# A change to a kernel

A Trainium2 kernel in raw Bass. Each change is traced through the code before it is run; then its result is given, and at the end why.

## The inputs

From the reference program:

~~~python
kernel_name = 'mk_decoder_preln_d1_seqx_r4_db1b48'
~~~

The reference program's inputs, by name, type and shape:

~~~text
x: float32 [4, 1024, 256]
ctx_1024: float32 [4, 77, 256]
L0_attn_Wq: float32 [256, 256]
L0_attn_Wk: float32 [256, 256]
L0_attn_Wv: float32 [256, 256]
L0_attn_Wo: float32 [256, 256]
L0_ffn_W_exp: float32 [256, 1024]
L0_ffn_b_exp: float32 [1024]
L0_ffn_up_weights: float32 [10, 512, 2, 2]
L0_ffn_up_bias: float32 [1024]
L0_ffn_down_weights: float32 [10, 512, 2, 2]
L0_ffn_W_con: float32 [1024, 256]
L0_ffn_b_con: float32 [256]
L0_ffn_down_bias: float32 [256]
~~~

## The kernel

This version passes the check below. Parts that the changes do not touch are left out, as marked.

~~~python
from contextlib import ExitStack
import concourse.bass as bass
from concourse import mybir
F32 = mybir.dt.float32
BF16 = mybir.dt.bfloat16
ALU = mybir.AluOpType
ACT = mybir.ActivationFunctionType
AX = mybir.AxisListType
P = 128
B, L, D = 4, 1024, 256
NH, HD = 16, 16
S = 77
HID = 1024
KD = D // P
TT = L // P
HALF = 512
# ... lines 17 to 35 stand in the diff
    return [(g, qc, kt) for g in range(NG) for qc in range(L // HALF) for kt in range((qc + 1) * HALF // P)]
def norm_units(kind, b, before=()):
    stats = [("stats", kind, b, i) for i in range(TT // 2)]
# ... lines 39 to 49 stand in the diff
    def back(b, before=()):
        halves = [[("turn_s", b, 2 * h), ("turn_s", b, 2 * h + 1), ("dist", b, h)] for h in range(2)]
# ... lines 52 to 82 stand in the diff
    steps = attention_steps()
    NS = len(steps)
    diag = [n for n, (g, qc, kt) in enumerate(steps) if kt * P >= qc * HALF]
    last_of = [n for n, (g, qc, kt) in enumerate(steps) if (kt + 1) * P == (qc + 1) * HALF]
# ... lines 87 to 91 left out
    plan = make_plan()
    item_of = {u: k for k, u in enumerate(u for u in plan if u[0] in ITEM_KINDS)}
    norm_of = {u[1:3]: k for k, u in enumerate(u for u in plan if u[0] == "variance")}
    def ready(*unit):
        return item_of[unit] + 1
    def made(*unit):
        return item_of[unit] // 2 + 1
    def bank(*unit):
# ... lines 100 to 106 stand in the diff
        return dram[b, 0:W_BLK * (T + 1) * CB].rearrange("(w t c) -> t w c", w=W_BLK, t=T + 1)[0:S]
    with ExitStack() as ctx:
        def sb(name, shape, dt=F32):
            return ctx.enter_context(nc.sbuf_tensor(name, shape, dt))
        def sem(name):
            return ctx.enter_context(nc.semaphore(name))
        X = sb("X", [P, B, TT, D])
        CTX = sb("CTX", [S, B, D])
        CTXT = sb("CTXT", [P, B, KD, S])
# ... lines 116 to 162 stand in the diff
        V1 = view(TT * NH * 32).rearrange("p (t h e) -> p t h e", t=TT, h=NH)
        A = view(A_PAIRS * 2 * HALF).rearrange("p (u j q) -> p u j q", u=A_PAIRS, j=2)
        ONT = view(2 * L).rearrange("p (g t) -> p g t", g=2)
        TR = view(HALF).rearrange("p (t e) -> p t e", e=32)
        BIAS2 = TR.rearrange("p t e -> p (t e)")[:, 0:D]
        TB = view(2 * HALF).rearrange("p (q t e) -> p q t e", q=2, e=32)
# ... lines 169 to 186 stand in the diff
        QUADS = MATRIX.rearrange("p m k -> p (m k)")[0:64, 0:4 * 2 * LOW * HT].rearrange("p (k u s m) -> p k u s m", k=4, u=2, s=LOW)
        PICK = W1R.rearrange("p m d -> p (m d)")[:, 0:4 * LOW * 2 * HT].rearrange("p (i u s v m) -> p i u s v m", i=2, u=2, s=LOW, v=2)
        BIT = W1R.rearrange("p m d -> p (m d)")[:, 512:512 + 2 * LOW].rearrange("p (x s) -> p x s", x=2)
        WIDEN = W1R.rearrange("p m d -> p (m d)")[0:64, 640:640 + LOW * P].rearrange("p (s q) -> p s q", s=LOW)
# ... lines 191 to 195 left out
        psW = ctx.enter_context(nc.psum_tensor("psW", [P, 2, HALF], F32))
# ... lines 197 to 203 left out
        s_ready = sem("s_ready")
        s_free = [sem("s_free_even"), sem("s_free_odd")]
# ... lines 206 to 210 left out
        s_split = sem("s_split")
# ... lines 212 to 221 left out
        s_dist_out = [sem(f"s_dist_out{b}") for b in range(B)]
        s_zero = sem("s_zero")
        s_dsk0 = sem("s_dsk0")
        s_kind = sem("s_kind")
        s_upto = sem("s_upto")
        s_path = sem("s_path")
        s_dsk_in = [sem("s_dsk_even"), sem("s_dsk_odd")]
        s_pre = sem("s_pre")
# ... lines 230 to 236 stand in the diff
        s_widen = sem("s_widen")
        s_choose = sem("s_choose")
        s_part = sem("s_part")
        s_pair = sem("s_pair")
# ... lines 241 to 255 left out
        def weight(u, st, o, i, r):
# ... lines 257 to 265 left out
        def _(sp):
# ... lines 267 to 278 left out
            def parts_out(b, m):
                for i in range(2):
                    sp.wait_ge(s_split, b * 8 + 4 * m + 2 * i + 2)
                    dst = qk_dram[b, i].rearrange("c (m p) t -> m p c t", m=2)[m]
                    sp.dma_start(dst, QP[:, m, i]).then_inc(s_parts_out, 16)
                sp.wait_ge(s_parts_out, b * 64 + 32 * (m + 1))
            def stack_in(b, g):
                if b * NG + g >= 2:
                    sp.wait_ge(s_qk, (b * NG + g - 1) * 2 * NS // NG)
                for slot in range(len(Q_PART)):
                    rows = slice(slot * HD, (slot + 1) * HD)
                    for i, (dst, part) in enumerate(((QST, Q_PART), (KST, K_PART))):
                        src = qk_dram[b, i, part[slot]].rearrange("(g j d) t -> g d j t", g=NG, j=GH)[g]
                        sp.dma_start(dst[rows, g % 2], src).then_inc(s_stack[g % 2], 16)
            def dist_out(b):
                sp.wait_ge(s_dn, b * 2 + 2)
                if b == 0:
                    sp.wait_ge(s_zero, 16 * B)
                wide = (W_BLK - 1) * CB
                sp.dma_start(by_row(dist_dram, b)[:, 0:W_BLK - 1], BACK[b][3][0:S, 0:wide].rearrange("p (w c) -> p w c", w=W_BLK - 1)
                             ).then_inc(s_dist_out[b], 16)
                sp.dma_start(by_row(dist_dram, b)[:, W_BLK - 1, 0:TAIL], BACK[b][3][0:S, wide:L]).then_inc(s_dist_out[b], 16)
            for u, w in enumerate((up_w, down_w)):
                sp.dma_start(W2E.rearrange("p m d -> p (m d)")[u * LOW * HT:(u + 1) * LOW * HT, 0:256],
                             w[0:LOW].rearrange("s (m q) o i -> (s m) (q o i)", m=HT)).then_inc(s_coef_in, 16)
                sp.dma_start(W2E.rearrange("p m d -> p (m d)")[12 * u:12 * (u + 1), 256:768],
                             w[LOW:N_STAGE].rearrange("s (r p) o i -> (s r) (p o i)", p=P)).then_inc(s_coef_in, 16)
                sp.dma_start(ROWB[HT * u:HT * (u + 1)], (b_exp, up_b)[u].rearrange("(m p) -> m p", p=P)).then_inc(s_coef_in, 16)
# ... lines 307 to 335 stand in the diff
        @block.gpsimd
        def _(pool):
            n_const = [0]
            def const(ins):
                ins.then_inc(s_const, 1)
                n_const[0] += 1
            const(pool.memset(IDENT[:], 0.0))
            const(pool.memset(ONES[:], 1.0))
# ... lines 344 to 353 stand in the diff
                                         base=L, pattern=[[-1, CB + 1]], channel_multiplier=-CB))
                pool.wait_ge(s_const, n_const[0])
                const(pool.affine_select(out=CORNER[:], in_=CORNER[:], compare_op=ALU.not_equal, fill=0.0,
                                         base=-32 * b, pattern=[[0, 1]], channel_multiplier=1))
            assert n_const[0] == N_CONST
            for b in range(1, B):
                pool.wait_ge(s_x_in[b - 1], 16)
                pool.dma_start(X[:, b], x[b].rearrange("(t p) d -> p t d", p=P)).then_inc(s_x_in[b], 16)
            for st in range(LOW):
                pool.tensor_copy(WIDEN[:, st].rearrange("p (h x l) -> p h x l", x=2, l=1 << st),
                                 IDENT[0:64, 0:64].rearrange("p (h l) -> p h l", l=1 << st).unsqueeze(2).to_broadcast(
                                     [64, 64 >> st, 2, 1 << st])).then_inc(s_widen, 1)
            def choose(n):
                _, g, k, _ = chains[n]
                st = LOW - 1 - k if g == 0 else k
# ... lines 369 to 385 left out
            for u in plan:
# ... lines 387 to 396 left out
                elif kind == "bias":
                    for n in range(LOW - 1, LOW + 1):
                        choose(n)
                elif kind == "w1" and u[1] == 3:
# ... lines 401 to 429 stand in the diff
                kind = u[0]
                if kind == "variance":
                    act.wait_ge(s_var, norm_of[u[1:]] + 1)
                    nc.scalar.activation(SD[:], VE[:], ACT.Sqrt).then_inc(s_sd, 1)
                elif kind == "qk":
                    _, b, i = u
                    m, s, h = i // 4, (i // 2) % 2, i % 2
                    if i == 0 and b >= 2:
                        act.wait_ge(s_dist_out[b - 2], 32)
                    act.wait_ge(s_ready, ready(*u))
                    nc.scalar.activation(QP[:, m, s, 0, h * HALF:(h + 1) * HALF], psW[:, bank(*u)], ACT.Copy,
                                         scale=0.25 if s == 0 else 1.0).then_inc(s_part1, 1)
                elif kind == "scores":
                    _, b, n, a = u
# ... lines 444 to 449 left out
                elif kind == "turn_s":
                    _, b, i = u
                    h, k = i // 2, i % 2
                    act.wait_ge(s_free[bank(*u)], made(*u))
                    SNT, SQT = BACK[b][0:2]
                    nc.scalar.activation(SQT[:, k, h * HALF:(h + 1) * HALF], SNT[:, k, h * HALF:(h + 1) * HALF],
# ... lines 456 to 461 stand in the diff
                                         ACT.Sqrt).then_inc(s_dn, 1)
                elif kind == "up" and u[1] % 2 == 0:
                    m = u[1]
                    act.wait_ge(s_ready, ready(*u))
                    nc.scalar.activation(W1R[:, m], psW[:, bank(*u), 0:DC], ACT.Copy, scale=weight(0, LOW, 0, 0, m // 2)).then_inc(s_part, 1)
                    nc.scalar.activation(W1R[:, m + 1], psW[:, bank(*u), 0:DC], ACT.Copy, scale=weight(0, LOW, 1, 0, m // 2)
                                         ).then_inc(s_free[bank(*u)], 1)
                elif kind == "mix":
                    _, g, st, r = u
                    a, c = pair(st, r)
                    old, new = HOME[g, st]
                    if (g, st) == (1, N_STAGE - 1):
                        act.wait_ge(s_wcon_in, 16)
                        act.wait_ge(s_ready, ready("chain", 1, LOW - 1, 1))
                    else:
                        before = (st - 1 if g == 0 else st + 1)
                        act.wait_ge(s_pair, mixed(g, before, HT // 2 - 1))
                    for o, d in enumerate((a, c)):
                        ins = nc.scalar.activation(new[:, d, 0:DC if g == 0 else D], old[:, a, 0:DC if g == 0 else D], ACT.Copy,
                                                   scale=weight(g, st, o, 0, r))
                    ins.then_inc(s_part, 1)
# ... lines 483 to 490 stand in the diff
                    nc.scalar.activation(HGE[:, h, m], psS[:, (n % 4) // 2, n % 2], ACT.Gelu,
                                         bias=BEFF[:, m:m + 1]).then_inc(s_gelu, 1)
        @block.vector
        def _(dve):
# ... lines 495 to 507 left out
            def heads_out(b, n):
# ... lines 509 to 512 left out
                dve.wait_ge(s_av, b * NS + n + 1)
# ... lines 514 to 519 left out
                vec(nc.vector.tensor_tensor(out=TB[:, qc, :, HD * (g % 2):HD * (g % 2 + 1)], in0=TR[:, :, 0:HD],
                                            in1=ZT[:].unsqueeze(2).to_broadcast([P, HALF // 32, HD]), op=ALU.mult))
                settled()
# ... lines 523 to 588 stand in the diff
                    dve.wait_ge(s_ready, ready(*u))
                    got, freed = psW[:, bank(*u)], s_free[bank(*u)]
                if kind == "context":
# ... lines 592 to 601 left out
                elif kind == "stats":
                    _, what, b, i = u
# ... lines 604 to 607 left out
                    if what == "ffn":
                        dve.wait_ge(s_free[bank("along", b, i)], made("along", b, i))
# ... lines 610 to 612 left out
                elif kind == "variance":
# ... lines 614 to 618 left out
                    nc.vector.tensor_scalar(VE[:], MV[:, :, 1], LN_EPS, None, ALU.add).then_inc(s_var, 1)
                elif kind == "rstd":
                    dve.wait_ge(s_sd, norm_of[u[1:]] + 1)
                    vec(nc.vector.reciprocal(RS[:], SD[:]))
                    settled()
# ... lines 624 to 631 stand in the diff
                    _, b, i = u
                    h, k = i // 2, i % 2
                    if kind == "turn_s" and i == 0 and b + 1 < B:
                        dve.wait_ge(s_parts_out, 64 * (b + 2))
                    dst = {"turn_x": XNT, "turn_s": BACK[b][0], "turn_f": XFT[b % 2]}[kind]
                    nc.vector.tensor_copy(dst[:, k, h * HALF:(h + 1) * HALF], got).then_inc(freed, 1)
                elif kind == "qk":
                    _, b, i = u
                    m, s, h = i // 4, (i // 2) % 2, i % 2
                    if i == 0 and b >= 2:
                        dve.wait_ge(s_dist_out[b - 2], 32)
                    part = [QP[:, m, s, c, h * HALF:(h + 1) * HALF] for c in range(PARTS)]
                    dve.wait_ge(s_part1, b * 8 + i + 1)
                    if b or i:
                        dve.wait_ge(s_split, b * 8 + i)
# ... lines 647 to 652 left out
                elif kind == "value":
                    _, b, i = u
# ... lines 655 to 661 left out
                elif kind in ("wo", "along"):
                    _, b, i = u
# ... lines 664 to 666 left out
                elif kind == "dist":
                    _, b, h = u
# ... lines 669 to 699 left out
                elif kind == "chain":
                    _, g, k, v = u
                    st, n = (LOW - 1 - k if g == 0 else k), 1 << k
# ... lines 703 to 706 left out
                    src = got[:, 0:nv * HT * n].rearrange("p (v m n) -> p v m n", v=nv, m=HT)
# ... lines 708 to 711 left out
                elif kind == "up":
                    if u[1] % 2:
                        m = u[1]
                        dve.wait_ge(s_part, mixed(0, LOW, m // 2))
                        dve.wait_ge(s_free[bank("up", m - 1)], made("up", m - 1))
                        nc.vector.scalar_tensor_tensor(out=W1R[:, m - 1], in0=got[:, 0:DC], scalar=weight(0, LOW, 0, 1, m // 2),
                                                       in1=W1R[:, m - 1], op0=ALU.mult, op1=ALU.add).then_inc(s_pair, 1)
                        nc.vector.scalar_tensor_tensor(out=W1R[:, m], in0=got[:, 0:DC], scalar=weight(0, LOW, 1, 1, m // 2),
                                                       in1=W1R[:, m], op0=ALU.mult, op1=ALU.add).then_inc(freed, 1)
                elif kind == "mix":
                    _, g, st, r = u
                    a, c = pair(st, r)
                    old, new = HOME[g, st]
                    cols = slice(0, DC if g == 0 else D)
                    dve.wait_ge(s_part, mixed(g, st, r))
                    for o, d in enumerate((a, c)):
                        ins = nc.vector.scalar_tensor_tensor(out=new[:, d, cols], in0=old[:, c, cols], scalar=weight(g, st, o, 1, r),
                                                             in1=new[:, d, cols], op0=ALU.mult, op1=ALU.add)
                    ins.then_inc(s_pair, 1)
                elif kind == "down":
                    nc.vector.tensor_copy(W2E[:, 2 * u[1]:2 * u[1] + 2, 0:D], got.rearrange("p (m d) -> p m d", m=2)).then_inc(freed, 1)
                elif kind == "bias":
# ... lines 734 to 744 stand in the diff
                    _, b, i = u
                    if i == 0:
                        if b:
                            for k in range(2):
                                dve.wait_ge(s_free[bank("out", b - 1, TT // 2 - 1 - k)], made("out", b - 1, TT // 2 - 1 - k))
# ... lines 750 to 752 left out
                    if b or i >= 2:
                        dve.wait_ge(s_out[i % 2], 16 * (b * TT // 4 + i // 2))
# ... lines 755 to 757 left out
        def _(pe):
            pe.wait_ge(s_const, N_CONST)
            pe.wait_ge(s_ones, 1)
            we = WE.rearrange("p u j q -> p (u j q)")[:, 0:KD * HID].rearrange("p (k h) -> p k h", k=KD)
            def scores(b, n, a):
# ... lines 763 to 773 left out
            def products(b, n):
# ... lines 775 to 790 left out
            for u in plan:
                kind = u[0]
                if kind in ITEM_KINDS:
                    if item_of[u] >= 2:
                        pe.wait_ge(s_free[bank(*u)], item_of[u] // 2)
                    W = psW[:, bank(*u)]
# ... lines 797 to 801 left out
                elif kind == "w_exp":
                    if u[1] == 0:
                        pe.wait_ge(s_we_in, 16)
                    for r in range(2):
                        for k in range(KD):
                            o = r * D + k * P
                            ins = nc.tensor.transpose(W[:, o:o + P], we[:, k, (2 * u[1] + r) * P:(2 * u[1] + r + 1) * P], IDENT[:])
                elif kind in ("turn_x", "turn_s", "turn_f"):
                    _, b, i = u
# ... lines 811 to 819 stand in the diff
                    if i == 0:
                        pe.wait_ge(s_free[bank("turn_x", b, 3)], made("turn_x", b, 3))
                        if b == 0:
# ... lines 823 to 826 left out
                elif kind == "value":
                    _, b, i = u
# ... lines 829 to 837 left out
                elif kind == "wo":
                    _, b, i = u
# ... lines 840 to 845 left out
                elif kind == "dist":
                    _, b, h = u
# ... lines 848 to 870 left out
                elif kind == "chain":
                    _, g, k, v = u
                    st, n = (LOW - 1 - k if g == 0 else k), 1 << k
# ... lines 874 to 884 left out
                elif kind == "down":
                    if u[1] == 0:
                        pe.wait_ge(s_pair, mixed(1, LOW, HT // 2 - 1))
                        for w in range(2):
                            pe.wait_ge(s_free[bank("chain", 1, LOW - 1, w)], made("chain", 1, LOW - 1, w))
# ... lines 890 to 898 left out
                elif kind == "along":
                    _, b, i = u
                    if i == 0:
# ... lines 902 to 908 stand in the diff
                    n = h * HT + m
                    if m == 0:
                        pe.wait_ge(s_free[bank("turn_f", b, 2 * h + 1)], made("turn_f", b, 2 * h + 1))
# ... lines 912 to 917 left out
                elif kind == "out":
                    _, b, i = u
                    h = i // 2
                    pe.wait_ge(s_gelu, b * 2 * HT + (h + 1) * HT)
                    for j in range(2):
                        c = (2 * (i % 2) + j) * P
                        for m in range(HT):
                            ins = nc.tensor.matmul(W[:, j * D:(j + 1) * D], HGE[:, h, m, c:c + P], W2E[:, m, 0:D],
# ... lines 926 to 933 stand in the diff
        'L0_ffn_up_weights', 'L0_ffn_up_bias', 'L0_ffn_down_weights', 'L0_ffn_W_con', 'L0_ffn_b_con', 'L0_ffn_down_bias']
def kernel(**inputs):
    import numpy as np
# ... lines 937 to 940 left out
    for name in _INS:
        a = np.ascontiguousarray(inputs[name])
        arrays[f"in_{name}"] = a
        args.append(nc.dram_tensor(f"in_{name}", a.shape, mybir.dt.from_np(a.dtype), kind="ExternalInput").ap())
    args.append(nc.dram_tensor("out_0", (B, L, D), F32, kind="ExternalOutput").ap())
# ... lines 946 to 948 left out
~~~

## The check

Each version is built for the chip and then run in the instruction-level simulator with its race detector on. The run must end, and the outputs must be finite and agree with the reference within bounds. A version can fail by a data race, a semaphore race, a deadlock, NaN or inf, wrong values, a read of memory that it has not written, or a refusal by the build. The simulator fills memory that was never written with NaN and refuses most reads of bytes that still belong to an earlier tile.

## Change 1, to the kernel above

~~~diff
--- before.py
+++ after.py
@@ -17,19 +17,21 @@
 HT = HID // P
 NG = 4
 GH = NH // NG
+LEAD, SLACK, LAST = 12, 4, 9
 PARTS = 3
 Q_PART = [0, 0, 0, 1, 1, 2]
 K_PART = [0, 1, 2, 0, 1, 0]
 STACK = len(Q_PART) * HD
 LN_EPS, Z_EPS = 1e-5, 1e-5
-W_BLK = 24
+W_BLK = 28
 CB = -(-L // W_BLK)
 TAIL = L - (W_BLK - 1) * CB
 T = S + W_BLK - 1
 BIG = 1e30
 N_STAGE, LOW = 10, 7
 DC = D + 1
-CH, GRP, RING = 25, 10, 20
+CH, GRP, RING = 13, 8, 16
+PAIR, LANES = 2, 64
 A_PAIRS = 5
 FILL = -(-W_BLK * (T + 1) * CB // P)
 def attention_steps():
@@ -39,11 +41,16 @@
     if before:
         stats = list(before[:2]) + sum(([s, u] for s, u in zip(stats, before[2:])), []) + stats[len(before) - 2:]
     return stats + [("variance", kind, b), ("rstd", kind, b)] + [("normal", kind, b, i) for i in range(TT // 2)]
-def spread(parts, fill):
-    plan = []
+def woven(parts, fill, weight=None):
+    weight = weight or [1] * len(parts)
+    out, done = [], 0
     for n, units in enumerate(parts):
-        plan += units + fill[n * len(fill) // len(parts):(n + 1) * len(fill) // len(parts)]
-    return plan
+        upto = len(fill) * sum(weight[:n + 1]) // sum(weight)
+        out.append(units + fill[done:upto])
+        done = upto
+    return out
+def flat(parts):
+    return [u for units in parts for u in units]
 def make_plan():
     ns = len(attention_steps())
     front = lambda b: norm_units("x", b) + [("turn_x", b, i) for i in range(4)] + [("qk", b, i) for i in range(8)]
@@ -52,31 +59,39 @@
         return norm_units("student", b, before) + sum(halves, [])
     values = lambda b: [("value", b, i) for i in range(TT // 2)]
     both = lambda b: [("scores", b, 0, a) for a in range(2)]
-    warp = [("warp_start",)] + [("forward", t) for t in range(T)] + [("moves",)] + [("backward", t) for t in reversed(range(T))]
+    wo = lambda b: [("wo", b, i) for i in range(TT // 2)]
+    warp = lambda w: ([("warp_start", w)] + [("forward", w, t) for t in range(T)] + [("moves", w)]
+                      + [("backward", w, t) for t in reversed(range(T))])
+    paths = lambda w: [("path", PAIR * w + i) for i in range(PAIR)]
     ready = lambda b: (norm_units("ffn", b, [("along", b, i) for i in range(TT // 2)])
                        + [("turn_f", b, i) for i in range(4)])
     chain = lambda u: [("chain", u, k, 0) for k in range(1, LOW)] + [("chain", u, LOW - 1, 1)]
     pairs = lambda u, st: [("mix", u, st, r) for r in range(HT // 2)]
-    blend = [[("coef", i) for i in range(3)] + chain(0) + [("up", m) for m in range(HT)],
-             pairs(0, 8) + pairs(0, 9) + [("bias",)] + [("w1", i) for i in range(4)] + chain(1),
-             pairs(1, 9) + pairs(1, 8) + pairs(1, 7) + [("down", i) for i in range(HT // 2)], []]
+    up = [("coef", i) for i in range(3)] + chain(0) + [("up", m) for m in range(HT)] + pairs(0, 8) + pairs(0, 9) + [("bias",)]
+    down = ([("w1", i) for i in range(4)] + chain(1) + pairs(1, 9) + pairs(1, 8) + pairs(1, 7)
+            + [("down", i) for i in range(HT // 2)])
+    def steps_of(b):
+        return [([("scores", b, n + 1, 0)] if n + 1 < ns else []) + ([("products", b, n - 1)] if n else [])
+                + ([("scores", b, n + 1, 1)] if n + 1 < ns else []) for n in range(ns)] + [[("products", b, ns - 1)]]
+    hidden = lambda b, h: [("hidden", b, h, m) for m in range(HT)]
+    outs = lambda b, h: [("out", b, 2 * h + i) for i in range(TT // 4)]
+    singles = lambda units: [[u] for u in units]
     plan = front(0) + [("w_exp", i) for i in range(4)] + values(0) + both(0)
-    for b in range(B):
-        steps = [([("scores", b, n + 1, 0)] if n + 1 < ns else []) + ([("products", b, n - 1)] if n else [])
-                 + ([("scores", b, n + 1, 1)] if n + 1 < ns else []) for n in range(ns)] + [[("products", b, ns - 1)]]
-        last = b + 1 == B
-        fill = back(b - 1) if b else [("context", i) for i in range(B)]
-        fill += blend[b] + ([] if last else front(b + 1))
-        plan += steps[0] + spread(steps[1:-3], fill) + sum(steps[-3:], [])
-        if not last:
-            plan += values(b + 1) + both(b + 1)
-        wo = [("wo", b, i) for i in range(TT // 2)]
-        plan += back(b, wo) if last else wo
-    plan += warp + ready(0)
-    for b in range(B):
-        plan += [("hidden", b, 0, m) for m in range(HT)]
-        plan += spread([[("hidden", b, 1, m)] for m in range(HT)], ready(b + 1) if b + 1 < B else [])
-        plan += [("out", b, i) for i in range(TT // 2)]
+    for b, fill in ((0, [("context", i) for i in range(B)] + up + front(1)), (1, back(0) + down + front(2))):
+        steps = steps_of(b)
+        plan += steps[0] + flat(woven(steps[1:-3], fill)) + flat(steps[-3:]) + values(b + 1) + both(b + 1) + wo(b)
+    steps = steps_of(2)
+    third = woven(steps[:LEAD], back(1)) + woven(steps[LEAD:-3], front(3)) + steps[-3:] + [values(3) + both(3) + wo(2)]
+    steps = steps_of(3)
+    fourth = woven(steps[:-LAST], back(2))
+    plan += flat(third[:LEAD + SLACK]) + flat(woven(third[LEAD + SLACK:] + fourth, warp(0))) + paths(0)
+    plan += flat(steps[-LAST:-4]) + flat(woven(steps[-4:], ready(0)))
+    plan += wo(3)[:2] + flat(woven(singles(back(3, wo(3))[2:]), hidden(0, 0)))
+    rest = [hidden(0, 1), ready(1), outs(0, 0) + outs(0, 1), hidden(1, 0) + hidden(1, 1), outs(1, 0) + outs(1, 1)]
+    pieces = woven(singles(rest[0]), rest[1]) + singles(rest[2] + rest[3] + rest[4])
+    plan += flat(woven(pieces, warp(1), [4 if piece[0][0] == "out" else 1 for piece in pieces])) + paths(1) + ready(2)
+    for b in (2, 3):
+        plan += hidden(b, 0) + flat(woven(singles(hidden(b, 1)), ready(3) if b == 2 else [])) + outs(b, 0) + outs(b, 1)
     return plan
 ITEM_KINDS = ("context", "w_exp", "turn_x", "qk", "value", "wo", "turn_s", "dist", "coef", "chain", "up", "w1", "down", "along", "turn_f", "out")
 def layer(nc, x, ctx_in, Wq, Wk, Wv, Wo, W_exp, b_exp, up_w, up_b, down_w, W_con, b_con, down_b, out):
@@ -100,7 +115,7 @@
         return item_of[unit] % 2
     qk_dram = nc.dram_tensor("qk_parts", (B, 2, PARTS, D, L), BF16, kind="Internal").ap()
     dist_dram = nc.dram_tensor("dist", (B, P * FILL), F32, kind="Internal").ap()
-    path_dram = nc.dram_tensor("path", (B, P * FILL), BF16, kind="Internal").ap()
+    path_dram = nc.dram_tensor("path", (B, P * FILL), F32, kind="Internal").ap()
     def by_step(dram, b):
         return dram[b, 0:W_BLK * T * CB].rearrange("(w t c) -> w t c", w=W_BLK, t=T)
     def by_row(dram, b):
@@ -116,47 +131,63 @@
         AA = sb("AA", [S, B])
         IDENT = sb("IDENT", [P, P])
         ONES = sb("ONES", [P, S])
-        WQKV = sb("WQKV", [P, KD, 3 * D])
         WOP = sb("WOP", [P, 2, D])
         BIAS = sb("BIAS", [P, D])
         BEFF = sb("BEFF", [P, HT])
         ZT = sb("ZT", [P, HALF // 32])
         MIXA = sb("MIXA", [P, 8, DC])
-        MATRIX = sb("MATRIX", [P, HT, P])
-        W1R = sb("W1R", [P, 8, DC])
+        FOLD = sb("FOLD", [P, 8 * DC + HT * P + 2 * LOW * 2 * HT + 2 * 4 * 3 * 4 + 2 * HT])
         W2E = sb("W2E", [P, HT, DC])
-        COEFL = sb("COEFL", [P, 2, LOW, 2, HT])
-        COEFH = sb("COEFH", [P, 2 * 4 * 3 * 4 + 2 * HT])
+        MORE = sb("MORE", [P, 2 * CH * CB])
         STATS = sb("STATS", [P, TT, 6])
         MV = sb("MV", [P, TT, 2])
         VE = sb("VE", [P, TT])
         SD = sb("SD", [P, TT])
         RS = sb("RS", [P, TT])
-        CORNER = sb("CORNER", [P, 1])
-        START = sb("START", [P, CB + 1])
+        CORNER = sb("CORNER", [LANES, 1])
+        START = sb("START", [LANES, CB + 1])
+        FIRST = sb("FIRST", [LANES, CB + 1], BF16)
         XX = sb("XX", [P, TT * D + KD * L])
         XN = XX[:, 0:TT * D].rearrange("p (t d) -> p t d", t=TT)
         XNT = XX[:, TT * D:TT * D + KD * L].rearrange("p (k t) -> p k t", k=KD)
         ARENA = sb("ARENA", [P, ARENA_WORDS])
         at = [0]
-        def view(words, dt=F32):
-            a = ARENA[:, at[0]:at[0] + words]
+        def view(words, dt=F32, of=None):
+            of = ARENA if of is None else of
+            a = of[:, at[0]:at[0] + words]
             at[0] += words
-            assert at[0] <= ARENA_WORDS, at[0]
+            assert at[0] <= of.shape[1], at[0]
             return a if dt == F32 else a.bitcast(dt)
+        W1R = view(8 * DC, of=FOLD).rearrange("p (m d) -> p m d", d=DC)
+        MATRIX = view(HT * P, of=FOLD).rearrange("p (m k) -> p m k", m=HT)
+        COEFL = view(2 * LOW * 2 * HT, of=FOLD).rearrange("p (u s v m) -> p u s v m", u=2, s=LOW, v=2)
+        COEFH = view(2 * 4 * 3 * 4 + 2 * HT, of=FOLD)
+        at[0] = 0
+        KIND = view(T * CB // 2, BF16, FOLD)[0:LANES].rearrange("p (t c) -> p t c", t=T)
+        forwards = at[0]
+        ROWS = view((RING + 1) * (CB + 1), of=FOLD)[0:LANES].rearrange("p (t c) -> p t c", t=RING + 1)
+        MINS = view(RING * CB, of=FOLD)[0:LANES].rearrange("p (t c) -> p t c", t=RING)
+        LEFT = view(GRP * CB // 2, BF16, FOLD)[0:LANES].rearrange("p (t c) -> p t c", t=GRP)
+        at[0] = forwards
+        REACH = view(RING * (CB + 1) // 2, BF16, FOLD)[0:LANES].rearrange("p (t c) -> p t c", t=RING)
+        TWO = view(RING * CB // 2, BF16, FOLD)[0:LANES].rearrange("p (t c) -> p t c", t=RING)
+        UPTO = view(GRP * CB // 2, BF16, FOLD)[0:LANES].rearrange("p (t c) -> p t c", t=GRP)
+        at[0] = 0
+        DSK = view(2 * CH * CB, of=MORE)[0:LANES].rearrange("p (u t c) -> p u t c", u=2, t=CH)
+        at[0] = 0
+        MARK = view(2 * GRP * CB, of=MORE)[0:LANES].rearrange("p (u t c) -> p u t c", u=2, t=GRP)
+        at[0] = 0
         def view_back():
             return (view(KD * L).rearrange("p (k t) -> p k t", k=KD), view(KD * L).rearrange("p (k t) -> p k t", k=KD),
                     view(L), view(L))
         QP = view(2 * 2 * PARTS * L // 2, BF16).rearrange("p (m s c t) -> p m s c t", m=2, s=2, c=PARTS)
         at[0] = 0
-        BACK = [view_back()] * (B - 1)
+        BACK = [view_back()] * B
         R1 = view(HALF)
+        WQKV = view(KD * 3 * D).rearrange("p (k n) -> p k n", k=KD)
         operands = at[0]
-        at[0] = 0
-        DSK = view(2 * CH * CB).rearrange("p (u t c) -> p u t c", u=2, t=CH)
-        KIND = view(T * CB // 2, BF16).rearrange("p (t c) -> p t c", t=T)
-        REACH = XX[:, 0:(T + 1) * (CB + 1) // 2].bitcast(BF16).rearrange("p (t c) -> p t c", t=T + 1)
-        TWO = XX[:, (T + 1) * (CB + 1) // 2:(T + 1) * (CB + 1) // 2 + RING * CB // 2].bitcast(BF16).rearrange("p (t c) -> p t c", t=RING)
+        at[0] -= HALF + KD * 3 * D
+        PT = view(PAIR * L)[0:S].rearrange("p (b t) -> p b t", b=PAIR)
         at[0] = operands
         QST = view(2 * GH * L // 2, BF16).rearrange("p (u j t) -> p u j t", u=2, j=GH)
         KST = view(2 * GH * L // 2, BF16).rearrange("p (u j t) -> p u j t", u=2, j=GH)
@@ -169,18 +200,10 @@
         ZERO = TB.rearrange("p q t e -> p (q t e)")[:, 0:FILL]
         WE = A
         at[0] = operands
-        BACK = BACK + [view_back()]
-        XN_LAST = view(TT * D).rearrange("p (t d) -> p t d", t=TT)
-        ROWS = view((RING + 1) * (CB + 1)).rearrange("p (t c) -> p t c", t=RING + 1)
-        MINS = view(RING * CB).rearrange("p (t c) -> p t c", t=RING)
-        LEFT = view(GRP * CB // 2, BF16).rearrange("p (t c) -> p t c", t=GRP)
-        UPTO = LEFT
-        at[0] = operands
         HGE = view(2 * HT * HALF).rearrange("p (u m t) -> p u m t", u=2, m=HT)
         OUTB = view(2 * 2 * D).rearrange("p (u t d) -> p u t d", u=2, t=2)
         XFT = [XNT, view(KD * L).rearrange("p (k t) -> p k t", k=KD)]
         XB = view(TT * D).rearrange("p (t d) -> p t d", t=TT)
-        PT = view(B * L)[0:S].rearrange("p (b t) -> p b t", b=B)
         RAWL = W2E.rearrange("p m d -> p (m d)")[0:2 * LOW * HT, 0:256].rearrange("p (q k) -> p k q", k=4)
         RAWH = W2E.rearrange("p m d -> p (m d)")[0:24, 256:768].rearrange("p (q k) -> p k q", k=4)
         ROWB = W2E.rearrange("p m d -> p (m d)")[0:2 * HT, 768:768 + P]
@@ -230,7 +253,7 @@
         s_row = sem("s_row")
         s_enter = sem("s_enter")
         s_reach = sem("s_reach")
-        s_path_out = [sem(f"s_path_out{b}") for b in range(B)]
+        s_path_out = [[sem(f"s_path_out{b}_{i}") for i in range(2)] for b in range(B)]
         s_pt_in = [sem(f"s_pt_in{b}") for b in range(B)]
         s_coef_in = sem("s_coef_in")
         s_wcon_in = sem("s_wcon_in")
@@ -307,29 +330,69 @@
             sp.wait_ge(s_const, N_CONST)
             for b in range(B):
                 sp.dma_start(dist_dram[b].rearrange("(p n) -> p n", p=P), ZERO).then_inc(s_zero, 16)
-            parts_out(0, 0)
-            stack_in(0, 0)
-            stack_in(0, 1)
-            parts_out(0, 1)
-            for b in range(B):
-                stack_in(b, 2)
-                if 0 < b < B - 1:
-                    dist_out(b - 1)
-                stack_in(b, 3)
-                if b == B - 1:
-                    dist_out(b - 1)
-                if b + 1 < B:
-                    for m in range(2):
-                        parts_out(b + 1, m)
-                        stack_in(b + 1, m)
-            dist_out(B - 1)
-            for t0, t1 in ((T // 2, T), (0, T // 2)):
-                sp.wait_ge(s_path, (T - t0) // GRP)
-                for b in range(B):
-                    sp.dma_start(by_step(path_dram, b)[:, t0:t1], KIND[32 * b:32 * b + W_BLK, t0:t1]).then_inc(s_path_out[b], 16)
-            for b in range(B):
-                for i in range(TT // 2):
-                    sp.wait_ge(s_free[bank("out", b, i)], made("out", b, i))
+            def path_out(w, g):
+                n = T // GRP - 1 - g
+                sp.wait_ge(s_path, w * T // GRP + n + 1)
+                for i in range(PAIR):
+                    b = PAIR * w + i
+                    sp.dma_start(by_step(path_dram, b)[:, g * GRP:(g + 1) * GRP], MARK[32 * i:32 * i + W_BLK, n % 2]
+                                 ).then_inc(s_path_out[b][n % 2], 16)
+            def path_in(b):
+                if b < PAIR:
+                    sp.wait_ge(s_ready, ready("value", B - 1, TT // 2 - 1))
+                    sp.wait_ge(s_split, 8 * B)
+                else:
+                    sp.wait_ge(s_ready, ready("along", b - PAIR, TT // 2 - 1))
+                for i in range(2):
+                    sp.wait_ge(s_path_out[b][i], 16 * ((T // GRP + 1 - i) // 2))
+                wide = (W_BLK - 1) * CB
+                sp.dma_start(PT[:, b % PAIR, 0:wide].rearrange("p (w c) -> p w c", w=W_BLK - 1), by_row(path_dram, b)[:, 0:W_BLK - 1]
+                             ).then_inc(s_pt_in[b], 16)
+                sp.dma_start(PT[:, b % PAIR, wide:L], by_row(path_dram, b)[:, W_BLK - 1, 0:TAIL]).then_inc(s_pt_in[b], 16)
+            def distances(w, k):
+                if k < 2:
+                    for i in range(PAIR):
+                        sp.wait_ge(s_dist_out[PAIR * w + i], 32)
+                        if w:
+                            for j in range(2):
+                                sp.wait_ge(s_path_out[i][j], 16 * ((T // GRP + 1 - j) // 2))
+                    if w == 0:
+                        sp.wait_ge(s_dsk0, 1)
+                else:
+                    sp.wait_ge(s_row, w * (T + 1) + (k - 1) * CH + 1)
+                for i in range(PAIR):
+                    sp.dma_start(DSK[32 * i:32 * i + W_BLK, k % 2], by_step(dist_dram, PAIR * w + i)[:, k * CH:(k + 1) * CH]
+                                 ).then_inc(s_dsk_in[k % 2], 16)
+            place = {u: k for k, u in enumerate(plan)}
+            early = [max(place["qk", b, 3], place["scores", b - 1, 3 * NS // NG, 0]) if b else 0 for b in range(B)]
+            late = [max(place["qk", b, 7], place["scores", b - 1, NS - 1, 1]) if b else 0 for b in range(B)]
+            for at_unit, u in enumerate(plan):
+                kind = u[0]
+                if kind == "qk" and u[2] % 4 == 3:
+                    parts_out(u[1], u[2] // 4)
+                    if u[1:] == (0, 3):
+                        stack_in(0, 0)
+                        stack_in(0, 1)
+                if at_unit in early[1:]:
+                    stack_in(early.index(at_unit), 0)
+                if at_unit in late[1:]:
+                    stack_in(late.index(at_unit), 1)
+                if kind == "scores" and u[3] == 0 and u[2] in (NS // NG, 2 * NS // NG):
+                    stack_in(u[1], u[2] * NG // NS + 1)
+                elif kind == "dist" and u[2] == 1:
+                    dist_out(u[1])
+                elif kind == "warp_start":
+                    for k in range(2):
+                        distances(u[1], k)
+                elif kind == "forward" and u[2] % CH == 0 and u[2] and u[2] + CH < T:
+                    distances(u[1], u[2] // CH + 1)
+                elif kind == "backward" and u[2] % GRP == 0:
+                    path_out(u[1], u[2] // GRP)
+                elif kind == "path":
+                    path_in(u[1])
+                elif kind == "out":
+                    _, b, i = u
+                    sp.wait_ge(s_free[bank(*u)], made(*u))
                     sp.dma_start(out[b].rearrange("(t p) d -> p t d", p=P)[:, 2 * i:2 * i + 2], OUTB[:, i % 2]).then_inc(s_out[i % 2], 16)
             for i in range(2):
                 sp.wait_ge(s_out[i], 16 * B * TT // 4)
@@ -344,10 +407,11 @@
             const(pool.memset(START[:], 1.0))
             const(pool.memset(ZERO, BIG))
             const(pool.memset(CORNER[:], BIG))
+            pool.memset(DSK, 0.0).then_inc(s_dsk0, 1)
             pool.wait_ge(s_const, n_const[0])
             const(pool.affine_select(out=IDENT[:], in_=IDENT[:], compare_op=ALU.not_equal, fill=1.0, base=0,
                                      pattern=[[-1, P]], channel_multiplier=1))
-            for b in range(B):
+            for b in range(PAIR):
                 lanes = slice(32 * b, 32 * b + 32)
                 pool.wait_ge(s_const, n_const[0])
                 const(pool.affine_select(out=START[lanes], in_=START[lanes], compare_op=ALU.is_ge, fill=0.0,
@@ -401,29 +465,6 @@
                     for i in range(4):
                         pool.wait_ge(s_free[bank("w1", i)], made("w1", i))
                     pool.dma_start(W1R[:, :, 0:D], W_con.rearrange("(m p) d -> p m d", p=P)).then_inc(s_wcon_in, 16)
-            def distances(k, b):
-                pool.dma_start(DSK[32 * b:32 * b + W_BLK, k % 2],
-                               by_step(dist_dram, b)[:, k * CH:(k + 1) * CH]).then_inc(s_dsk_in[k % 2], 16)
-            for b in range(B - 1):
-                pool.wait_ge(s_dist_out[b], 32)
-            pool.memset(DSK, 0.0).then_inc(s_dsk0, 1)
-            pool.wait_ge(s_dsk0, 1)
-            for k in range(2):
-                for b in range(B - 1):
-                    distances(k, b)
-            pool.wait_ge(s_dist_out[B - 1], 32)
-            for k in range(2):
-                distances(k, B - 1)
-            for k in range(2, T // CH):
-                pool.wait_ge(s_row, (k - 1) * CH + 1)
-                for b in range(B):
-                    distances(k, b)
-            wide = (W_BLK - 1) * CB
-            for b in range(B):
-                pool.wait_ge(s_path_out[b], 2 * 16)
-                pool.dma_start(PT[:, b, 0:wide].rearrange("p (w c) -> p w c", w=W_BLK - 1), by_row(path_dram, b)[:, 0:W_BLK - 1]
-                               ).then_inc(s_pt_in[b], 16)
-                pool.dma_start(PT[:, b, wide:L], by_row(path_dram, b)[:, W_BLK - 1, 0:TAIL]).then_inc(s_pt_in[b], 16)
         @block.scalar
         def _(act):
             for u in plan:
@@ -456,6 +497,8 @@
                                          ACT.Square).then_inc(s_sqt, 1)
                 elif kind == "dist":
                     _, b, h = u
+                    if (b, h) == (B - 1, 0):
+                        act.wait_ge(s_dist_out[B - 2], 32)
                     act.wait_ge(s_free[bank(*u)], made(*u))
                     DSQ, DN = BACK[b][2:4]
                     nc.scalar.activation(DN[0:S, h * HALF:(h + 1) * HALF], DSQ[0:S, h * HALF:(h + 1) * HALF],
@@ -483,8 +526,6 @@
                 elif kind == "hidden":
                     _, b, h, m = u
                     n = h * HT + m
-                    if m == 0 and b == 0:
-                        act.wait_ge(s_dist_out[B - 1], 32)
                     if m == 0 and b:
                         act.wait_ge(s_ready, ready("out", b - 1, 2 * h + 1))
                     act.wait_ge(s_hid, b * 2 * HT + n + 1)
@@ -523,66 +564,68 @@
                 if g % 2:
                     nc.vector.transpose(ONT[:, g // 2, qc * HALF:(qc + 1) * HALF],
                                         TB[:, qc].rearrange("p t e -> p (t e)")).then_inc(s_ont, 1)
-            def warp_start():
+            def warp_start(w):
                 vec(nc.vector.memset(ROWS[:, 0], BIG))
                 settled()
+                nc.vector.tensor_copy(FIRST[:], START[:])
                 nc.vector.tensor_copy(ROWS[:, 0, 0:1], CORNER[:]).then_inc(s_row, 1)
-            def find_kinds(g, part):
+            def find_kinds(w, g, part):
                 r, rows = g * GRP % RING, slice(g * GRP, (g + 1) * GRP)
                 mine = ROWS[:, r + 1:r + GRP + 1]
                 if part == 0:
                     nc.vector.tensor_tensor(out=KIND[:, rows], in0=mine[:, :, 1:CB + 1], in1=mine[:, :, 0:CB], op=ALU.is_ge).then_inc(s_kind, 1)
                 elif part == 1:
-                    if g:
-                        dve.wait_ge(s_kind, 3 * g)
+                    if w or g:
+                        dve.wait_ge(s_kind, 3 * (w * T // GRP + g))
                     nc.vector.tensor_tensor(out=LEFT, in0=MINS[:, r:r + GRP], in1=mine[:, :, 0:CB], op=ALU.is_gt).then_inc(s_kind, 1)
                 elif part == 2:
-                    dve.wait_ge(s_kind, 3 * g + 2)
+                    dve.wait_ge(s_kind, 3 * (w * T // GRP + g) + 2)
                     nc.vector.tensor_tensor(out=KIND[:, rows], in0=KIND[:, rows], in1=LEFT, op=ALU.add).then_inc(s_kind, 1)
-            def forward(t):
+            def forward(w, t):
                 above = ROWS[:, (t - 1) % RING + 1 if t else 0]
                 row, least = ROWS[:, t % RING + 1], MINS[:, t % RING]
                 if t % CH == 0:
                     k = t // CH
-                    dve.wait_ge(s_dsk_in[k % 2], 16 * B * (k // 2 + 1))
-                dve.wait_ge(s_row, t + 1)
+                    dve.wait_ge(s_dsk_in[k % 2], 16 * PAIR * (w * T // CH // 2 + k // 2 + 1))
+                dve.wait_ge(s_row, w * (T + 1) + t + 1)
                 nc.vector.tensor_tensor(out=least, in0=above[:, 1:CB + 1], in1=above[:, 0:CB], op=ALU.min).then_inc(s_pre, 1)
                 nc.vector.stream_shuffle(row[:, 0:1], above[:, CB:CB + 1], FROM_LEFT).then_inc(s_pre, 1)
-                dve.wait_ge(s_pre, 2 * t + 2)
+                dve.wait_ge(s_pre, 2 * (w * T + t) + 2)
                 nc.vector.tensor_tensor_scan(row[:, 1:CB + 1], least, DSK[:, t // CH % 2, t % CH], row[:, 0:1],
                                              ALU.min, ALU.add).then_inc(s_row, 1)
-                if t >= GRP and t % GRP in (0, 3, 6):
-                    find_kinds(t // GRP - 1, t % GRP // 3)
-            def moves():
-                dve.wait_ge(s_row, T + 1)
+                if t >= GRP and t % GRP in (0, 2, 4):
+                    find_kinds(w, t // GRP - 1, t % GRP // 2)
+            def moves(w):
+                dve.wait_ge(s_row, (w + 1) * (T + 1))
                 for part in range(3):
-                    find_kinds(T // GRP - 1, part)
-                dve.wait_ge(s_kind, 3 * T // GRP)
-                nc.vector.tensor_copy(REACH[:, T], START[:]).then_inc(s_reach, 1)
-            def backward(t):
+                    find_kinds(w, T // GRP - 1, part)
+                dve.wait_ge(s_kind, 3 * (w + 1) * T // GRP)
+            def backward(w, t):
                 n = T - 1 - t
-                below, row, two = REACH[:, t + 1], REACH[:, t], TWO[:, t % RING]
-                dve.wait_ge(s_reach, n + 1)
+                below, row, two = REACH[:, (t + 1) % RING] if n else FIRST[:], REACH[:, t % RING], TWO[:, t % RING]
+                if w or n:
+                    dve.wait_ge(s_reach, w * T + n)
                 nc.vector.tensor_tensor(out=two, in0=below[:, 0:CB], in1=below[:, 1:CB + 1], op=ALU.add).then_inc(s_enter, 1)
                 nc.vector.stream_shuffle(row[:, CB:CB + 1], below[:, 0:1], FROM_RIGHT).then_inc(s_enter, 1)
-                dve.wait_ge(s_enter, 2 * n + 2)
+                dve.wait_ge(s_enter, 2 * (w * T + n) + 2)
                 nc.vector.tensor_tensor_scan(row[:, 0:CB][:, ::-1], KIND[:, t][:, ::-1], two[:, ::-1], row[:, CB:CB + 1],
                                              ALU.subtract, ALU.is_lt).then_inc(s_reach, 1)
                 if t % GRP == 0:
-                    dve.wait_ge(s_reach, n + 2)
-                    mark(t // GRP, 0)
-                    mark(t // GRP, 1)
-            def mark(g, part):
+                    dve.wait_ge(s_reach, w * T + n + 1)
+                    mark(w, t // GRP)
+            def mark(w, g):
                 rows, r = slice(g * GRP, (g + 1) * GRP), g * GRP % RING
                 n = T // GRP - 1 - g
-                if part == 0:
-                    if n:
-                        dve.wait_ge(s_path, n)
-                    nc.vector.scalar_tensor_tensor(out=UPTO, in0=KIND[:, rows], scalar=1.0, in1=TWO[:, r:r + GRP],
-                                                   op0=ALU.min, op1=ALU.is_lt).then_inc(s_upto, 1)
-                else:
-                    dve.wait_ge(s_upto, n + 1)
-                    nc.vector.tensor_tensor(out=KIND[:, rows], in0=UPTO, in1=REACH[:, rows, 1:CB + 1], op=ALU.subtract).then_inc(s_path, 1)
+                done = w * T // GRP + n
+                if done:
+                    dve.wait_ge(s_path, done)
+                nc.vector.scalar_tensor_tensor(out=UPTO, in0=KIND[:, rows], scalar=1.0, in1=TWO[:, r:r + GRP],
+                                               op0=ALU.min, op1=ALU.is_lt).then_inc(s_upto, 1)
+                if n >= 2:
+                    for i in range(PAIR):
+                        dve.wait_ge(s_path_out[PAIR * w + i][n % 2], 16 * (n // 2))
+                dve.wait_ge(s_upto, done + 1)
+                nc.vector.tensor_tensor(out=MARK[:, n % 2], in0=UPTO, in1=REACH[:, r:r + GRP, 1:CB + 1], op=ALU.subtract).then_inc(s_path, 1)
             for u in plan:
                 kind = u[0]
                 if kind in ITEM_KINDS and kind != "qk" and not (kind == "up" and u[1] % 2 == 0):
@@ -624,8 +667,7 @@
                 elif kind == "normal":
                     _, what, b, i = u
                     for t in (2 * i, 2 * i + 1):
-                        dst = XN_LAST if (what, b) == ("student", B - 1) else XN
-                        ins = nc.vector.tensor_scalar(dst[:, t], X[:, b, t], MV[:, t, 0:1], RS[:, t:t + 1],
+                        ins = nc.vector.tensor_scalar(XN[:, t], X[:, b, t], MV[:, t, 0:1], RS[:, t:t + 1],
                                                       ALU.subtract, ALU.mult)
                     ins.then_inc(s_xn, 1)
                 elif kind in ("turn_x", "turn_s", "turn_f"):
@@ -734,11 +776,11 @@
                     dve.wait_ge(s_pair, mixed(0, N_STAGE - 1, HT // 2 - 1))
                     vec(nc.vector.tensor_tensor(out=BEFF[:], in0=COEFH[:, 96 + HT:96 + 2 * HT], in1=W1R[:, :, D], op=ALU.add))
                 elif kind == "warp_start":
-                    warp_start()
+                    warp_start(*u[1:])
                 elif kind == "forward":
                     forward(*u[1:])
                 elif kind == "moves":
-                    moves()
+                    moves(*u[1:])
                 elif kind == "backward":
                     backward(*u[1:])
                 elif kind == "out":
@@ -811,9 +853,8 @@
                     h, k = i // 2, i % 2
                     what = {"turn_x": "x", "turn_s": "student", "turn_f": "ffn"}[kind]
                     pe.wait_ge(s_xn, 4 * norm_of[what, b] + 2 * h + 2)
-                    src = XN_LAST if (what, b) == ("student", B - 1) else XN
                     for t in range(4):
-                        ins = nc.tensor.transpose(W[:, t * P:(t + 1) * P], src[:, 4 * h + t, k * P:(k + 1) * P], IDENT[:])
+                        ins = nc.tensor.transpose(W[:, t * P:(t + 1) * P], XN[:, 4 * h + t, k * P:(k + 1) * P], IDENT[:])
                 elif kind == "qk":
                     _, b, i = u
                     m, s, h = i // 4, (i // 2) % 2, i % 2
@@ -902,7 +943,7 @@
                         pe.wait_ge(s_pt_in[b], 32)
                     for j in range(2):
                         t = 2 * i + j
-                        ins = nc.tensor.matmul(W[:, j * D:(j + 1) * D], PT[:, b, t * P:(t + 1) * P], CTX[:, b],
+                        ins = nc.tensor.matmul(W[:, j * D:(j + 1) * D], PT[:, b % PAIR, t * P:(t + 1) * P], CTX[:, b],
                                                start=True, stop=True)
                 elif kind == "hidden":
                     _, b, h, m = u
@@ -926,8 +967,8 @@
                                                    start=m == 0, stop=m == HT - 1)
                 if kind in ITEM_KINDS:
                     ins.then_inc(s_ready, 1)
-N_CONST = 5 + 1 + 2 * B
-ARENA_WORDS = 27686
+N_CONST = 5 + 1 + 2 * PAIR
+ARENA_WORDS = 29184
 FROM_LEFT = [W_BLK] + list(range(W_BLK - 1)) + list(range(W_BLK, 32))
 FROM_RIGHT = list(range(1, 32)) + [31]
 _INS = ['x', 'ctx_1024', 'L0_attn_Wq', 'L0_attn_Wk', 'L0_attn_Wv', 'L0_attn_Wo', 'L0_ffn_W_exp', 'L0_ffn_b_exp',
~~~

### Trace

1. The hunks in order.
 - Constants: W_BLK 28, CH 13, GRP 8, RING 16, PAIR 2, LANES 64.
 - Plan: `woven`/`flat`; the warp is split by pairs and mixed into attention and FFN units.
 - `path_dram` becomes F32.
 - Buffers: FOLD holds W1R, MATRIX, COEFL, COEFH and aliases KIND, ROWS, MINS, LEFT, REACH, TWO, UPTO. MORE holds DSK/MARK. FIRST is new. WQKV moves into ARENA. PT overlies R1 and WQKV. BACK is one region for all b.
 - `s_path_out` becomes [b][parity].
 - SP follows the plan and takes over the distance and path DMAs; pool loses them and clears DSK early.
 - ACT: a wait is added at dist(3,0) and one removed at hidden(0).
 - DVE: warp functions take w; `mark` writes MARK. PE: XN_LAST goes, and PT is indexed b % PAIR.

2. Shapes. T = 77+27 = 104, CB = 37, TAIL = 1024-999 = 25, FILL = ceil(28*105*37/128) = 850, and TB, which ZERO slices, has 1024 words. T/CH = 8 and T/GRP = 13, both exact. FOLD is 2056+1024+224+112 = 3416 words. The forward views take 1924+646+592+148 = 3310, and the backward ones 1924+304+296+148. MORE is 962; MARK needs 592. All fit.

3. Arena. QP or BACK takes 6144, R1 512 and WQKV 1536, so `operands` = 8192. Then QST, KST and V1 take 4096 each, A 5120, ONT 2048, TR 512, TB 1024: 29184, exactly ARENA_WORDS. The FFN views end at 21504.

4. SBUF total in words: X 8192, CTX 1024, CTXT 616, AA/IDENT/ONES 209, WOP/BIAS/BEFF/ZT 792, MIXA 2056, FOLD 3416, W2E 2056, MORE 962, statistics 88, CORNER/START/FIRST 58, XX 4096, ARENA 29184. That is 52749 words, 210996 bytes. The Trainium skill's SBUF page gives about 208 KiB usable, so about 1,800 bytes remain before small padding. Lines 191 to 195 are left out. The printed sum fits.

5. Forward counts. Each w adds 105 to `s_row`, so `w * (T + 1) + t + 1` is right. `s_pre` uses w*T. Distances k=2 is issued at t=13 and waits for 14 = 1+13 rows, so slot 0 is free. At t=78, k=7 waits for 79. At t=91, 91+13 < 104 is false. DVE waits `16 * PAIR * (4w + k//2 + 1)`: 32 at k=0, 128 at k=6, 160 at w=1 k=0. Each chunk's increments are consumed before the next of its parity is issued.

6. Ring of 16. Does forward(16) overwrite row 0 before `find_kinds(0)` has read it? Its parts run at t=8, 10, 12, and part 2 waits for `s_kind` 2, which completes both readers. The last group runs in `moves` after `s_row` 105, and `s_kind` 39 then protects the aliased backward views.

7. Backward. n=0 reads FIRST, whose copy precedes the `s_row` increment on the same FIFO engine. REACH slots use (t+1)%16 and t%16; `mark` at t=96 reads slots 0..7, which are rows 96..103. `s_path` runs 13w+n, and path_out waits for one more. Even n gives 7 DMAs and odd n 6, matching (13+1-i)//2. At n=2, MARK slot 0 waits for 16 on both batches of the pair.

8. MARK overlies DSK, and lanes 28 to 31 are cleared only once. What does w=1 add there? Lane 28 stays at BIG in w=0: KIND is 1, LEFT is 0, START is 0 because 1024-28*37 is negative. Then (1-0) < 0 gives REACH 0, UPTO is 0 and MARK is 0-0. Exact zeros remain, and the barrier lane feeding lane 0 stays BIG. The DSK DMAs for w=1 wait for all w=0 path_out counts (112 and 96), so the MARK reads are over.

9. FOLD against the weights. Warp(0) begins after `down`, whose DVE copies wait on PE readiness. The W_con DMA into W1R and the pool's choices feed those PE units. Mix work on ACT is joined through `s_part` and `s_pair`. KIND therefore overwrites nothing still needed.

10. PT over R1/WQKV. `path_in(0)` waits for the last value(3) and `s_split` 32. Paths(0) follows values(3), which lie at the end of `third`. For b=2 and 3 it waits for along(0,3) and along(1,3), both before paths(1). PT is therefore both free and reachable. The DMA is F32 to F32, legal on SP; the Trainium skill's DMA page restricts casting to GpSimd, and no cast remains.

11. One BACK region. QP(3) is written after back(1), with ACT and DVE waiting for `s_dist_out[1]`. turn_s(2,0) waits for `s_parts_out` 256. Back(3) has no qk before it: DN is guarded by the new wait for `s_dist_out[2]`. May DVE write DSQ(3) while ACT reads DSQ(2)? The student-3 `rstd` waits for an `s_sd` increment that ACT issues after dist(2,1); that closes it. The removed hidden wait guarded DN under HGE, and they are now disjoint.

12. SP order. stack_in(b,0) sits at or after scores(b-1,36,0) and waits for (4b-1)*24, which is steps 0..35. stack_in(b,1) waits for 96b at scores(b-1,47,1). Groups 2 and 3 come at n=12 and 24. dist_out(0) and (1) precede warp_start(0), and all distances precede warp(1). Every wait is met by units no later in the plan, so no cycle appears.

13. Norm sequences. The order ..., student 2, ffn 0, student 3, ffn 1 never interleaves; `norm_of` supplies the counts. XN is rewritten only after DVE's turn copies have waited for the PE reads. XFT[0] = XNT is rewritten by ready(0) after value(3), and by ready(2) after hidden(0). XFT[1], OUTB, XB and HGE start after the last scores and products.

14. BIAS2 overlies TR, which heads_out still uses while ready(0) is woven into the last four steps. The lines that load BIAS2 are left out, so no finding is drawn; the risk stays open.

15. Weighing. The counts, rings, aliases and SP order all close. The riskiest new access is the w=1 DSK DMA over MARK, closed by `sp.wait_ge(s_path_out[i][j], ...)`, with exact zeros in the spare lanes. The remaining doubts are the narrow SBUF margin and the hidden BIAS2 load. The forecast is a pass.

Verdict before the run: it passes the check (chance of passing: 75 in 100).

### Result

The version failed with a data race.

~~~text
RaceCondition: Single-core race (core 0)
READ(FOLD) without proper synchronization with prior op WRITE(FOLD) which is DVE instruction #133, but this READ is only synchronized with DVE instructions through #132.
Prior Instruction I-2854 : DVE TensorScalarPtr out=[dt.float32@FOLD_set+1799:[[3416, 128], [1, 257]]] in=[dt.float32@psW_set+512:[[1024, 128], [1, 257]], dt.float32@FOLD_set+3379:[[3416, 128], [1, 1]], dt.float32@FOLD_set+1799:[[3416, 128], [1, 257]]] op0=AluOpType.mult reverse0=False op1=AluOpType.add reverse1=False apply_transpose=False is_tensor_scalar_addr=False is_scalar_tensor_tensor=True is_tensor_tensor_scan=False negate_second_output=False  update:S[s_free_odd]++1
Current Instruction I-2865 : DVE TensorScalarPtr wait:S[s_part]>=8 out=[dt.float32@W2E_set+1285:[[2056, 128], [1, 257]]] in=[dt.float32@FOLD_set+1799:[[3416, 128], [1, 257]], dt.float32@FOLD_set+3335:[[3416, 128], [1, 1]], dt.float32@W2E_set+1285:[[2056, 128], [1, 257]]] op0=AluOpType.mult reverse0=False op1=AluOpType.add reverse1=False apply_transpose=False is_tensor_scalar_addr=False is_scalar_tensor_tensor=True is_tensor_tensor_scan=False negate_second_output=False 
~~~

## Trying a fix

The offset 1799 is 7 * 257, so both instructions touch `W1R[:, 7]`, now inside FOLD. DVE #133, the prior instruction, is the second `scalar_tensor_tensor` of `("up", 7)`; it signals only `s_free_odd`. The current one is stage 8's mix, writing `W2E[:, 5]` (1285 = 5 * 257). Its `s_part` wait of 8 leads through ACT's `s_pair` wait to the first write of `("up", 7)`, which is #132. The new `up` list puts `pairs(0, 8)` straight behind the `up` units; before, `blend` put them in the next batch, with other units between that likely supplied the missing wait. A repair needs a completion wait on `("up", 7)`'s second write before stage 8 reads it. DVE's mix is the place, since block 7 is the upper operand that DVE reads. Other printed mixes signal `s_pair` on their last write, so they do not share the slip.

~~~diff
--- before.py
+++ after.py
@@ -767,4 +767,6 @@
                     cols = slice(0, DC if g == 0 else D)
                     dve.wait_ge(s_part, mixed(g, st, r))
+                    if (g, st) == (0, LOW + 1):
+                        dve.wait_ge(s_free[bank("up", HT - 1)], made("up", HT - 1))
                     for o, d in enumerate((a, c)):
                         ins = nc.vector.scalar_tensor_tensor(out=new[:, d, cols], in0=old[:, c, cols], scalar=weight(g, st, o, 1, r),
~~~

The wait names the very increment carried by #133, and `made` gives its count in that bank. The increment comes earlier on DVE, so no deadlock arises; PE reuses the bank only after the counted release, so later increments are ordered. No memory or count changes. The risk is a second fault hidden behind this early one: the many aliases in FOLD and ARENA, or BIAS2 over TR, whose load is not printed. That keeps the forecast only moderately favourable. Chance of passing: 62 in 100.

The patched version passed the check.

The pass confirms that waiting for the second write of `("up", 7)` closes the reported race and that no further fault stops the check; the patched version was not run on a chip. The patch cures the fault and keeps the whole change. Its wait stands in all four stage 8 mixes, though only the one that reads `W1R[:, 7]` needs it.

## Why change 1 failed

The rule that decides the case, from the message: a read after a write on the same engine needs a wait or an explicit drain that covers that write, and program order alone does not count.

Before the change, the units between supplied that wait, bank reuse among them. PE waits for `s_free` before it fills a bank again, and DVE waits for `s_ready` of the new item.

The Trainium skill's VectorE page says the DRAIN does not protect such a read, but that one intervening DVE op removed the measured hazard. Six DVE ops of the first three `mix` units lie between, so harm on a chip is unlikely although the checker objects.

The trace in hindsight. Step 9 stopped short. Its sentence "Mix work on ACT is joined through `s_part` and `s_pair`." holds for ACT, which reads the lower block of each pair, but the step leaves out DVE's own read of `W1R[:, 7]`. It looked at FOLD for the later KIND overwrite and never followed `up(7)` into stage 8. Step 15 then drew the false conclusion, "The forecast is a pass."

Setting the two plans side by side would have shown it. Previously `front(1)`, `values(1)`, `wo` and `back(0)` stood between `up` and `pairs(0, 8)`, and their items reused both banks. In the new list the first such items are those of `front(1)`, which come only after the pairs and `bias`. `up(5)` is safe, since `up(7)` reuses its bank.

The space sums of steps 2 to 4 and the counts of steps 5 and 12 recount correctly. The doubts that step 15 named, the SBUF margin and the hidden BIAS2 load, did not stop the patched version.

To carry over. When a reordering of the plan brings a consumer next to its producer, check that some wait still covers the last write it reads, whether the increment sits on that write or on a later compute instruction of the same engine, and name any wait between them, bank reuse included, that used to supply the order.
